# A change to a kernel

A Trainium2 kernel in raw Bass. Each change is traced through the code before it is run; then its result is given, and at the end why.

## The inputs

From the reference program:

~~~python
kernel_name = 'mk_lm_tower_d2_tok_ids256_r4_55a10f'
~~~

The reference program's inputs, by name, type and shape:

~~~text
x: int32 [8, 1024]
L0_tok_emb1: float32 [128, 64]
L0_tok_emb2: float32 [128, 64]
L0_tok_W: float32 [64, 128]
L0_tok_b: float32 [64]
L0_ffn_W1: float32 [64, 256]
L0_ffn_b1: float32 [256]
L0_ffn_Wg: float32 [256, 8]
L0_ffn_bg: float32 [8]
L0_ffn_Wd: float32 [8, 256, 64]
L0_ffn_bd: float32 [8, 64]
L1_attn_w1: float32 [128, 64]
L1_attn_b1: float32 [128]
L1_attn_wd: float32 [128, 1, 5]
L1_attn_bd: float32 [128]
L1_attn_gamma: float32 [128]
L1_attn_beta: float32 [128]
L1_attn_rmean: float32 [128]
L1_attn_rvar: float32 [128]
L1_attn_A: float32 [128]
L1_attn_Bm: float32 [128, 8]
L1_attn_Cm: float32 [128, 8]
L1_attn_Dv: float32 [128]
L1_attn_w2: float32 [64, 128]
L1_attn_b2: float32 [64]
L1_ffn_Wr: float32 [64, 64]
L1_ffn_br: float32 [64]
L1_ffn_W1: float32 [64, 64, 128]
L1_ffn_b1: float32 [64, 128]
L1_ffn_W2: float32 [64, 128, 64]
L1_ffn_b2: float32 [64, 64]
~~~

## The kernel

This version passes the check below. Parts that the changes do not touch are left out, as marked.

~~~python
from contextlib import ExitStack
import concourse.bass as bass
from concourse import mybir
ALU = mybir.AluOpType
ACT = mybir.ActivationFunctionType
AX = mybir.AxisListType.X
F32 = mybir.dt.float32
BF16 = mybir.dt.bfloat16
F16 = mybir.dt.float16
I32 = mybir.dt.int32
U32 = mybir.dt.uint32
P = 128
D = 64
SEQS, SEQ = 8, 1024
T = SEQ // P
HALVES = 2
PAIRS = SEQS // 2 // HALVES
TH = SEQS * T // HALVES
VOCAB = 128
HID = 256
CH = HID // P
E8 = 8
TAPS = 5
STATE = 8
EX = 64
HID2 = 128
TOP = 2
# ... lines 28 to 30 left out
GROUP = 4
GROUPS = BLOCKS // GROUP
SLOTS = BLOCKS * P
W65 = D + 1
PARTS = 3
# ... lines 36 to 38 left out
def lm_tower(nc, a, out):
    ctx = ExitStack()
    with ctx:
        def sb(name, shape, dt=F32):
            return ctx.enter_context(nc.sbuf_tensor(name, shape, dt))
        def sem(name):
            return ctx.enter_context(nc.semaphore(name))
# ... lines 46 to 48 left out
        table_parts = sb("table_parts", [VOCAB, 3, 2, D], BF16)
        ffn_w1 = sb("ffn_w1", [P, PARTS, HID], BF16)
        ffn_b1 = sb("ffn_b1", [P, CH])
        ffn_wg = sb("ffn_wg", [P, CH, E8])
        ffn_bg = sb("ffn_bg", [P, E8])
        ffn_wd = sb("ffn_wd", [P, CH, E8, D])
        ffn_bd = sb("ffn_bd", [T * E8, T, D])
        ssm_w1t = sb("ssm_w1t", [P, PARTS, P], BF16)
        ssm_col = sb("ssm_col", [P, 8])
        ssm_taps = sb("ssm_taps", [P, TAPS])
        ssm_bc = sb("ssm_bc", [P, 2, STATE])
        ssm_bn = sb("ssm_bn", [P, 6])
        ssm_w2bc = sb("ssm_w2bc", [P, D])
        ssm_w2d = sb("ssm_w2d", [P, D])
        ssm_b2 = sb("ssm_b2", [P, D])
        moe_wr = sb("moe_wr", [P, PARTS, EX], BF16)
        moe_br = sb("moe_br", [P, EX])
# ... lines 66 to 68 left out
        ident = sb("ident", [P, P])
        ident16 = sb("ident16", [P, P], F16)
        before = sb("before", [P, P], BF16)
# ... lines 72 to 74 left out
        rank_e8 = sb("rank_e8", [P, E8])
        idx_all = sb("idx_all", [P, 2, TH * P], BF16)
        h_all = sb("h_all", [P, HALVES * TH, D])
        xn_all = sb("xn_all", [P, HALVES * TH, 2 * D], F16)
        top_val = sb("top_val", [P, HALVES * TH, TOP])
        top_idx = sb("top_idx", [P, HALVES * TH, TOP])
        hots = sb("hots", [P, 2, 2, SEQ], BF16)
        hot = [hots[:, s, :, :] for s in range(2)]
        h = [sb(f"h{s}", [P, T, D]) for s in range(2)]
        xca = sb("xca", [P, EX * (TH + 1) // 2])
        xc, acc = (xca[:, k * T * D:(k + 1) * T * D].rearrange("p (t d) -> p t d", d=D) for k in range(2))
        seg_keep = xca[:, :].bitcast(BF16).rearrange("p (e t) -> p e t", e=EX)
        stat = sb("stat", [P, 6, T])
        stat_i = sb("stat_i", [P, T], I32)
        xn = [sb(f"xn{s}", [P, T, W65]) for s in range(2)]
        xs = [sb(f"xs{s}", [P, T, 4, D], F16) for s in range(2)]
        xt = [sb(f"xt{s}", [P, SEQ], F16) for s in range(2)]
# ... lines 92 to 98 stand in the diff
        fd = [sb(f"fd{s}", [P, T, E8]) for s in range(2)]
        fe = [sb(f"fe{s}", [P, T, E8]) for s in range(2)]
        selt = [sb(f"selt{s}", [T * E8, P]) for s in range(2)]
        pad = TAPS // 2
        up = sb("up", [P, 2, EX * (TH + 1) // 2])
        gst = sb("gst", [P, 2, EX * (TH + 1) // 2])
# ... lines 105 to 110 stand in the diff
            used[0] += cols
            return v if dt == F32 else v.bitcast(dt)
        emb, emb_t, tok_w = early(VOCAB, 2 * D), early(2 * D, VOCAB), early(D, 2 * D)
        tok_b, tok_wt, ssm_w2 = early(P, D), early(2 * D, D), early(D, P)
        ssm_w1 = early(P, 2 * D)
        table = early(VOCAB, 2 * D).rearrange("p (k d) -> p k d", k=2)
        ids = early(SEQS * T, P, I32)
        used[0] = EX * (TH + 1) // 2
# ... lines 119 to 126 left out
        yconv = [ht[:, s, 0, :] for s in range(2)]
        ysilu = [ht[:, s, 1, :] for s in range(2)]
# ... lines 129 to 151 left out
        wide = [ctx.enter_context(nc.psum_tensor(f"wide{i}", [P, 512], F32)) for i in range(4)]
        trp = [ctx.enter_context(nc.psum_tensor(f"trp{i}", [P, 512], F32)) for i in range(2)]
        outp = [ctx.enter_context(nc.psum_tensor(f"outp{i}", [P, 512], F32)) for i in range(2)]
# ... lines 155 to 174 left out
        hot_ready, xn_ready, ctx_done = sem("hot_ready"), sem("xn_ready"), sem("ctx_done")
        fd_ready, selp_ready, d_done = sem("fd_ready"), sem("selp_ready"), sem("d_done")
        conv_done, scan_done = sem("conv_done"), sem("scan_done")
        tok_mm, tr_ready, s_ready, pv_done = sem("tok_mm"), sem("tr_ready"), sem("s_ready"), sem("pv_done")
        h_ready, flog_ready, d_ready = sem("h_ready"), sem("flog_ready"), sem("d_ready")
        selt_mm, bd_ready, u_ready = sem("selt_mm"), sem("bd_ready"), sem("u_ready")
        mout_ready, rlog_ready = sem("mout_ready"), sem("rlog_ready")
        tanh_done, xt_ready, exp_done = sem("tanh_done"), sem("xt_ready"), sem("exp_done")
        gelu_done, fexp_done, selt_done = sem("gelu_done"), sem("fexp_done"), sem("selt_done")
        silu1_done, silu2_done, xn_saved = sem("silu1_done"), sem("silu2_done"), sem("xn_saved")
# ... lines 185 to 194 left out
        w1_loaded, w1_split, b2_loaded, split_step = sem("w1_loaded"), sem("w1_split"), sem("b2_loaded"), sem("split_step")
        out_ready, out_stored = sem("out_ready"), sem("out_stored")
        N_SETUP_LOADS = 27
        LN = ("attention", "experts8", "ssm", "router")
        TR = 2 * (3 + len(LN) - 1)
# ... lines 200 to 207 stand in the diff
            return row(v).to_broadcast([n, v.shape[0]])
        class Group:
            def __init__(self, i, n):
                self.i, self.n = i, n
# ... lines 212 to 215 left out
        def experts(eng, half, g):
            at = slice(g.n, g.n + 1) if g.i is None else bass.ds(g.i * 2 + g.n, 1)
# ... lines 218 to 236 left out
        def alone(eng):
            eng.sem_inc(waits_passed, 1)
# ... lines 239 to 326 left out
        def _(pool):
# ... lines 328 to 344 left out
            pool.tensor_tensor(ssm_bn[:, 5:6], ssm_bn[:, 4:5], ssm_bn[:, 3:4], ALU.pow).then_inc(bn_rstd, 1)
            at = 0
            for c in range(EX // STAGE_E):
                pool.wait_ge(w1_loaded, 32 * (c + 1))
                for part in range(PARTS):
# ... lines 350 to 352 left out
                    pool.wait_ge(split_step, at)
                    if part < PARTS - 1:
                        pool.tensor_tensor(moe_w1f, moe_w1f, dst, ALU.subtract).then_inc(split_step, 1)
                        at += 1
                        pool.wait_ge(split_step, at)
                pool.sem_inc(w1_split, 1)
            for half in range(HALVES):
                pool.wait_ge(rows_ready, half + 1)
                pool.wait_ge(xn_saved, 2 * PAIRS * (half + 1))
                if half == 0:
                    pool.wait_ge(zero_stored, 16 * HALVES * (SLOTS * D // P // (TH * D)))
                for t in range(TH):
                    for k in range(TOP):
                        pool.indirect_dma_start(
                            out=xs_dram[half][:, :],
                            out_offset=bass.IndirectOffsetOnAxis(ap=rows[half][:, k, t:t + 1], axis=0),
                            in_=xn_all[:, half * TH + t, :], in_offset=None).then_inc(scattered[half], 16)
            for half in range(HALVES):
                if half == 0:
                    pool.wait_ge(scattered[1], 16 * TOP * TH)
# ... lines 373 to 381 left out
        def _(act):
            act.wait_ge(setup_t, 5)
            act.activation(emb_t[:, :], trp[0][:, 0:P], ACT.Copy).then_inc(setup_c, 1)
            act.activation(tok_wt[:, :], trp[0][:, P:P + D], ACT.Copy).then_inc(setup_c, 1)
            act.activation(ssm_w1f, trp[0][:, 2 * P:3 * P], ACT.Copy).then_inc(setup_c, 1)
            act.activation(moe_b1[:, :], trp[0][:, 3 * P:3 * P + EX], ACT.Copy).then_inc(setup_c, 1)
            act.wait_ge(w_loaded, 16 * N_SETUP_LOADS)
            act.activation(ssm_bn[:, 2:3], ssm_col[:, 6:7], ACT.Exp).then_inc(decay_ready, 1)
            def evacuate(it, half, stage, s):
                for k, dst in enumerate((xt, xt_high, xt_low) if stage == 0 else (xt,)):
# ... lines 392 to 435 stand in the diff
                with act.Fori(0, PAIRS) as it:
                    main(it, half)
                for k in range(4):
                    act.wait_ge(cnt_mm, 4 * half + k + 1)
                    bank = (trp + outp)[k]
                    act.activation(cnt[:, 16 * k:16 * (k + 1), 1:TH + 1],
                                   bank[:, :].rearrange("p (e t) -> p e t", t=TH), ACT.Copy).then_inc(cnt_ready, 1)
                act.wait_ge(gdiff_ready, half + 1)
                act.activation(gates[:, half * TH:(half + 1) * TH, 2], gates[:, half * TH:(half + 1) * TH, 2],
                               ACT.Exp).then_inc(gexp_done, 1)
            for half in range(HALVES):
                def turned(g):
                    u = parity(g)
                    act.wait_ge(xbt_mm, g + (half * GROUPS + 1))
                    act.activation(xbt[:, u, :], trp[u][:, 0:GROUP * P // 2].bitcast(F16), ACT.Copy).then_inc(xbt_ready, 1)
                def hidden(g):
# ... lines 452 to 454 left out
                    for j, e in enumerate(es):
                        last = act.activation(hbt[:, u, j * P:(j + 1) * P], wide[u][:, j * P:(j + 1) * P], ACT.Relu,
                                              bias=moe_b1[:, bass.ds(e, 1)])
                    last.then_inc(hb_ready, 1)
                pipeline(act, turned, hidden)
        @block.tensor
        def _(pe):
            pe.wait_ge(consts, 9)
            pe.wait_ge(w_loaded, 16 * N_SETUP_LOADS)
            pe.transpose(trp[0][:, 0:P], emb[:, :], ident[:, :]).then_inc(setup_t, 1)
            pe.transpose(trp[0][:, P:P + D], tok_w[:, :], ident[0:D, 0:D]).then_inc(setup_t, 1)
            pe.transpose(trp[0][:, 2 * P:3 * P], ssm_w1[:, :], ident[:, :]).then_inc(setup_t, 1)
            pe.transpose(trp[1][:, 0:D], ssm_w2[:, :], ident[0:D, 0:D]).then_inc(setup_t, 1)
            pe.transpose(trp[0][:, 3 * P:3 * P + EX], moe_b1r, ident[0:EX, 0:EX]).then_inc(setup_t, 1)
            pe.wait_ge(setup_c, 2)
            for k in range(2):
                pe.matmul(outp[k][:, 0:D], emb_t[k * D:(k + 1) * D, :], tok_wt[k * D:(k + 1) * D, :],
                          start=True, stop=True).then_inc(table_mm, 1)
            pe.wait_ge(table_ready, 1)
            pe.wait_ge(setup_c, 4)
# ... lines 475 to 481 stand in the diff
                        pe.wait_ge(xt_ready, count(it, half, TR, n - 1))
                    alone(pe)
                    for t in range(T):
                        first = (1, 0, 2)[k]
                        rows_ = xs[s][:, t, first:first + 2, :].rearrange("p k d -> p (k d)")
                        last = pe.transpose(trp[n % 2][:, :].bitcast(F16)[:, t * P:(t + 1) * P], rows_, ident16[:, :])
                    last.then_inc(tr_ready, 1)
            def xt_there(it, half, stage, s):
                pe.wait_ge(xt_ready, count(it, half, TR, tr_index(stage, s) + (3 if stage == 0 else 1)))
            def by_parts(out_, weights, moving, weights_move=False):
                for part in range(PARTS):
                    w = weights(part)
# ... lines 494 to 592 stand in the diff
                pe.wait_ge(picks_ready, half + 1)
                for k in range(4):
                    pe.matmul((trp + outp)[k][:, :], ones[:, :],
                              picks[:, :, 16 * k:16 * (k + 1)].rearrange("p t e -> p e t"),
                              start=True, stop=True).then_inc(cnt_mm, 1)
                for k in range(4):
                    pe.matmul(wide[k][:, :], before[:, :], picks[:, 8 * k:8 * (k + 1), :].rearrange("p t e -> p (t e)"),
                              start=True, stop=True).then_inc(place_mm, 1)
                pe.wait_ge(eb_ready, half + 1)
                pe.matmul(outp[0][0:1, 0:BLOCKS], eb[:, :], ident[:, 0:BLOCKS], start=True, stop=True).then_inc(expert_mm, 1)
            pe.wait_ge(expert_ready, HALVES)
            pe.wait_ge(moe_loaded, 16)
            pe.wait_ge(w1_split, EX // STAGE_E)
            even_group = pe.alloc_register("even_group")
            odd_group = [None]
            for half in range(HALVES):
                before_ = half * GROUPS
                def turn(g):
# ... lines 611 to 616 left out
                    for j in range(GROUP):
                        last = pe.transpose(trp[u][:, 0:GROUP * P // 2].bitcast(F16)[:, j * P:(j + 1) * P], xb[:, u, j, :], ident16[:, :])
                    last.then_inc(xbt_mm, 1)
                def up_projection(g):
# ... lines 621 to 631 left out
                    last.then_inc(hb_mm, 1)
# ... lines 633 to 643 left out
        def _(dve):
            at = [0]
            base = [None]
            def step(ins):
                at[0] += 1
                ins.then_inc(dve_step, 1)
                dve.wait_ge(dve_step, at[0] if base[0] is None else base[0] + at[0])
# ... lines 651 to 692 left out
            dve.sem_inc(table_ready, 1)
# ... lines 694 to 701 left out
            dve.sem_inc(setup_done, 2)
            def bc(ap, shape):
                return ap.to_broadcast(shape)
            SH = [P, T, D]
            def layernorm(src, s):
                alone(dve)
                step(dve.tensor_reduce(stat[:, 0, :], src, AX, ALU.add))
                step(dve.tensor_scalar(stat[:, 0, :], stat[:, 0, :], 1.0 / D, None, ALU.mult))
                step(dve.tensor_tensor(xc[:, :, :], src, bc(stat[:, 0, :].unsqueeze(2), SH), ALU.subtract))
                step(dve.tensor_tensor(xn[s][:, :, 0:D], xc[:, :, :], xc[:, :, :], ALU.mult))
                step(dve.tensor_reduce(stat[:, 1, :], xn[s][:, :, 0:D], AX, ALU.add))
                step(dve.tensor_scalar(stat[:, 1, :], stat[:, 1, :], 1.0 / D, LN_EPS, ALU.mult, ALU.add))
                step(dve.tensor_scalar(stat_i[:, :], stat[:, 1, :].bitcast(I32), 1, None, ALU.arith_shift_right))
                step(dve.tensor_scalar(stat[:, 2, :].bitcast(I32), stat_i[:, :], -1.0, float(RSQRT_SEED), ALU.mult, ALU.add))
                for _ in range(3):
                    step(dve.scalar_tensor_tensor(stat[:, 3, :], stat[:, 2, :], -0.5, stat[:, 2, :], ALU.mult, ALU.mult))
                    step(dve.tensor_tensor(stat[:, 3, :], stat[:, 3, :], stat[:, 1, :], ALU.mult))
                    step(dve.scalar_tensor_tensor(stat[:, 2, :], stat[:, 3, :], 1.5, stat[:, 2, :], ALU.add, ALU.mult))
                step(dve.tensor_tensor(xn[s][:, :, 0:D], xc[:, :, :], bc(stat[:, 2, :].unsqueeze(2), SH), ALU.mult))
            def split(stage, s):
                step(dve.tensor_copy(xs[s][:, :, 1, :], xn[s][:, :, 0:D]))
                step(dve.tensor_tensor(xs[s][:, :, 2, :], xn[s][:, :, 0:D], xs[s][:, :, 1, :], ALU.subtract))
                if stage == 0:
# ... lines 725 to 730 stand in the diff
                    dve.sem_inc(hot_ready, 1)
                for s in range(2):
# ... lines 733 to 805 stand in the diff
                if half == 1:
                    dve.wait_ge(w1_split, EX // STAGE_E)
                for s in range(2):
                    step(dve.memset(up[:, s, 0:pad], 0.0))
                    step(dve.memset(up[:, s, pad + SEQ:2 * pad + SEQ], 0.0))
                looped(PAIRS, DVE_MAIN, lambda it, half=half: main(it, half))
                tiles = slice(half * TH, (half + 1) * TH)
                OH = [P, TH, EX]
                for k in range(TOP):
# ... lines 815 to 817 left out
                dve.sem_inc(picks_ready, 1)
                step(dve.tensor_tensor(gates[:, tiles, 2], top_val[:, tiles, 1], top_val[:, tiles, 0], ALU.subtract))
                dve.sem_inc(gdiff_ready, 1)
# ... lines 821 to 833 left out
                dve.sem_inc(eb_ready, 1)
# ... lines 835 to 849 left out
                dve.sem_inc(rows_ready, 1)
# ... lines 851 to 860 left out
                dve.sem_inc(expert_ready, 1)
            for u in range(2):
                dve.sem_inc(yb_stored[u], 16)
                dve.sem_inc(yb_ready, 1)
            dve.wait_ge(b2_loaded, 16)
            for half in range(HALVES):
                def results(g):
# ... lines 868 to 871 left out
                    for j, e in enumerate(es):
                        last = dve.tensor_tensor(yb[:, u, j, :], outp[u][:, j * D:(j + 1) * D],
                                                 moe_b2[:, bass.ds(e, 1), :].rearrange("p a n -> p (a n)"), ALU.add)
                    last.then_inc(yb_ready, 1)
                pipeline(dve, results)
            for g in range(SEQS):
                half, t0 = g * T // TH, g * T % TH
                tiles = slice(g * T, (g + 1) * T)
                dve.wait_ge(gathered[g], 16 * TOP * T)
                for k in range(TOP):
                    y = yg[half][:, k, t0:t0 + T, :]
# ... lines 883 to 889 stand in the diff
    from concourse import mybir as _mybir
    from concourse.bass_utils import run_bass_kernel_spmd as _run
    nc = _bacc.Bacc("TRN2", target_bir_lowering=False, num_devices=1)
    arrays, handles = {}, {}
# ... lines 894 to 897 left out
    result = nc.dram_tensor("out_0", (SEQS, SEQ, D), F32, kind="ExternalOutput").ap()
# ... lines 899 to 901 left out
~~~

## The check

Each version is built for the chip and then run in the instruction-level simulator with its race detector on. The run must end, and the outputs must be finite and agree with the reference within bounds. A version can fail by a data race, a semaphore race, a deadlock, NaN or inf, wrong values, a read of memory that it has not written, or a refusal by the build. The simulator fills memory that was never written with NaN and refuses most reads of bytes that still belong to an earlier tile.

## Change 1, to the kernel above

~~~diff
--- before.py
+++ after.py
@@ -92,7 +92,6 @@
         xt_high, xt_low = ([hots[:, s, k, :].bitcast(F16) for s in range(2)] for k in range(2))
         ering = sb("ering", [P, 4, 512])
         ht = sb("ht", [P, 2, CH, SEQ])
-        dtmp = ering[:, 0:2, :].rearrange("p a (e d) -> p a e d", d=D)
         gate = sb("gate", [P, 8, T, E8])
         gate1 = sb("gate1", [P, 4, T])
         selp = [sb(f"selp{s}", [P, T, E8]) for s in range(2)]
@@ -105,6 +104,7 @@
         lg = [up[:, s, pad:pad + T * EX].rearrange("p (t e) -> p t e", e=EX) for s in range(2)]
         v8 = [sb(f"v8{s}", [P, T, 8]) for s in range(2)]
         i8 = [sb(f"i8{s}", [P, T, 8], U32) for s in range(2)]
+        dtmp = [gst[:, s, 0:SEQ].rearrange("p (a e d) -> p a e d", a=2, d=D) for s in range(2)]
         used = [0]
         def early(rows_, cols, dt=F32):
             v = gst[0:rows_, used[0] // (EX * (TH + 1) // 2), used[0] % (EX * (TH + 1) // 2):][:, 0:cols]
@@ -200,8 +200,11 @@
         SJ = 2 * 2 * T
         def count(it, half, n, k):
             return it * n + (half * PAIRS * n + k)
+        ORDER = ((0, 0), (0, 1), (1, 0), (2, 0), (1, 1), (2, 1), (3, 0), (3, 1))
+        HALF = T // 2
         def tr_index(stage, s):
-            return 3 * s if stage == 0 else 6 + 2 * (stage - 1) + s
+            at = ORDER.index((stage, s))
+            return 3 * at if at < 2 else at + 4
         def row(v):
             return v.rearrange("(a n) -> a n", a=1)
         def bcast_rows(v, n):
@@ -392,44 +395,66 @@
                     n = tr_index(stage, s) + k
                     act.wait_ge(tr_ready, count(it, half, TR, n + 1))
                     act.activation(dst[s][:, :], trp[n % 2][:, :].bitcast(F16), ACT.Copy).then_inc(xt_ready, 1)
+            def tanh(it, half, s):
+                act.wait_ge(tok_mm, count(it, half, 2, s + 1))
+                act.activation(h[s][:, :, :].rearrange("p t d -> p (t d)"), outp[s][:, :], ACT.Tanh).then_inc(tanh_done, 1)
+            def exponentials(it, half, s, first, last):
+                for j in range(s * 2 * T + first, s * 2 * T + last):
+                    act.wait_ge(s_ready, count(it, half, SJ, j + 1))
+                    if j >= 4:
+                        act.wait_ge(pv_done, count(it, half, SJ, j - 3))
+                    act.activation(ering[:, j % 4, :], wide[j % 4][:, :], ACT.Exp, scale=D ** -0.5).then_inc(exp_done, 1)
+            def gelu(it, half, s):
+                for c in range(CH):
+                    for g in range(2):
+                        q = (s * CH + c) * 2 + g
+                        act.wait_ge(h_ready, count(it, half, 8, q + 1))
+                        act.activation(ht[:, s, c, g * 512:(g + 1) * 512], wide[q % 4][:, :], ACT.Gelu,
+                                       bias=ffn_b1[:, c:c + 1]).then_inc(gelu_done, 1)
+            def gate_exp(it, half, s):
+                act.wait_ge(fd_ready, count(it, half, 2, s + 1))
+                act.activation(fe[s][:, :, :], fd[s][:, :, :], ACT.Exp).then_inc(fexp_done, 1)
+            def selection(it, half, s):
+                act.wait_ge(selt_mm, count(it, half, 2, s + 1))
+                act.activation(selt[s][:, :], outp[s][0:T * E8, 64:64 + P], ACT.Copy).then_inc(selt_done, 1)
+            def silu1(it, half, s):
+                for g in range(2):
+                    act.wait_ge(u_ready, count(it, half, 4, s * 2 + g + 1))
+                    act.activation(up[:, s, pad + g * 512:pad + (g + 1) * 512], wide[s * 2 + g][:, :], ACT.Silu,
+                                   bias=ssm_col[:, 0:1]).then_inc(silu1_done, 1)
+            def silu2(it, half, s):
+                act.wait_ge(conv_done, count(it, half, 2, s + 1))
+                act.activation(ysilu[s], yconv[s], ACT.Silu, bias=ssm_bn[:, 1:2], scale=ssm_bn[:, 0:1]).then_inc(silu2_done, 1)
+            def save_rows(it, half, s):
+                act.activation(xn_all[:, bass.ds((it * 2 + (half * 2 * PAIRS + s)) * T, T), :], xs[s][:, :, 1:3, :].rearrange("p t k d -> p t (k d)"),
+                               ACT.Copy).then_inc(xn_saved, 1)
             def main(it, half):
-                for s in range(2):
-                    act.wait_ge(tok_mm, count(it, half, 2, s + 1))
-                    act.activation(h[s][:, :, :].rearrange("p t d -> p (t d)"), outp[s][:, :], ACT.Tanh).then_inc(tanh_done, 1)
-                for s in range(2):
-                    evacuate(it, half, 0, s)
-                    for i in range(2 * T):
-                        j = s * 2 * T + i
-                        act.wait_ge(s_ready, count(it, half, SJ, j + 1))
-                        if j >= 4:
-                            act.wait_ge(pv_done, count(it, half, SJ, j - 3))
-                        act.activation(ering[:, j % 4, :], wide[j % 4][:, :], ACT.Exp, scale=D ** -0.5).then_inc(exp_done, 1)
-                for s in range(2):
-                    evacuate(it, half, 1, s)
-                    for c in range(CH):
-                        for g in range(2):
-                            q = (s * CH + c) * 2 + g
-                            act.wait_ge(h_ready, count(it, half, 8, q + 1))
-                            act.activation(ht[:, s, c, g * 512:(g + 1) * 512], wide[q % 4][:, :], ACT.Gelu,
-                                           bias=ffn_b1[:, c:c + 1]).then_inc(gelu_done, 1)
-                for s in range(2):
-                    act.wait_ge(fd_ready, count(it, half, 2, s + 1))
-                    act.activation(fe[s][:, :, :], fd[s][:, :, :], ACT.Exp).then_inc(fexp_done, 1)
-                    act.wait_ge(selt_mm, count(it, half, 2, s + 1))
-                    act.activation(selt[s][:, :], outp[s][0:T * E8, 64:64 + P], ACT.Copy).then_inc(selt_done, 1)
-                for s in range(2):
-                    evacuate(it, half, 2, s)
-                    for g in range(2):
-                        act.wait_ge(u_ready, count(it, half, 4, s * 2 + g + 1))
-                        act.activation(up[:, s, pad + g * 512:pad + (g + 1) * 512], wide[s * 2 + g][:, :], ACT.Silu,
-                                       bias=ssm_col[:, 0:1]).then_inc(silu1_done, 1)
-                for s in range(2):
-                    act.wait_ge(conv_done, count(it, half, 2, s + 1))
-                    act.activation(ysilu[s], yconv[s], ACT.Silu, bias=ssm_bn[:, 1:2], scale=ssm_bn[:, 0:1]).then_inc(silu2_done, 1)
-                for s in range(2):
-                    evacuate(it, half, 3, s)
-                    act.activation(xn_all[:, bass.ds((it * 2 + (half * 2 * PAIRS + s)) * T, T), :], xs[s][:, :, 1:3, :].rearrange("p t k d -> p t (k d)"),
-                                   ACT.Copy).then_inc(xn_saved, 1)
+                tanh(it, half, 0)
+                tanh(it, half, 1)
+                evacuate(it, half, 0, 0)
+                exponentials(it, half, 0, 0, 2 * T)
+                evacuate(it, half, 0, 1)
+                evacuate(it, half, 1, 0)
+                gelu(it, half, 0)
+                exponentials(it, half, 1, 0, 2)
+                gate_exp(it, half, 0)
+                exponentials(it, half, 1, 2, T + 3)
+                selection(it, half, 0)
+                exponentials(it, half, 1, T + 3, 2 * T)
+                evacuate(it, half, 2, 0)
+                silu1(it, half, 0)
+                evacuate(it, half, 1, 1)
+                gelu(it, half, 1)
+                gate_exp(it, half, 1)
+                silu2(it, half, 0)
+                selection(it, half, 1)
+                evacuate(it, half, 2, 1)
+                silu1(it, half, 1)
+                evacuate(it, half, 3, 0)
+                save_rows(it, half, 0)
+                silu2(it, half, 1)
+                evacuate(it, half, 3, 1)
+                save_rows(it, half, 1)
             act.wait_ge(setup_done, 1)
             act.wait_ge(bd_loaded, 16 * (2 * CH + T))
             for half in range(HALVES):
@@ -475,7 +500,7 @@
             pe.wait_ge(setup_done, 1)
             pe.wait_ge(bd_loaded, 16 * (2 * CH + T))
             def transposes(it, half, stage, s):
-                pe.wait_ge(xn_ready, count(it, half, 8, stage * 2 + s + 1))
+                pe.wait_ge(xn_ready, count(it, half, 8, ORDER.index((stage, s)) + 1))
                 for k in range(3 if stage == 0 else 1):
                     n = tr_index(stage, s) + k
                     if n >= 2:
@@ -494,99 +519,122 @@
                     last = pe.matmul(out_, moving if weights_move else w, w if weights_move else moving,
                                      start=(part == 0), stop=(part == PARTS - 1))
                 return last
+            def embedding(it, half, s):
+                pe.wait_ge(hot_ready, count(it, half, 2, s + 1))
+                for t in range(T):
+                    for k in range(2):
+                        for part in range(3):
+                            last = pe.matmul(outp[s][:, t * D:(t + 1) * D], hot[s][:, k, t * P:(t + 1) * P],
+                                             table_parts[:, part, k, :], start=(k + part == 0), stop=(k + part == 3))
+                last.then_inc(tok_mm, 1)
+            def scores(it, half, s, i):
+                j = s * 2 * T + i
+                if j >= 4:
+                    pe.wait_ge(exp_done, count(it, half, SJ, j - 3))
+                m, g = i % T, i // T
+                pe.matmul(wide[j % 4][:, :], xt[s][:, m * P:(m + 1) * P], xt_high[s][:, g * 512:(g + 1) * 512],
+                          start=True, stop=False)
+                pe.matmul(wide[j % 4][:, :], xt[s][:, m * P:(m + 1) * P], xt_low[s][:, g * 512:(g + 1) * 512],
+                          start=False, stop=True).then_inc(s_ready, 1)
+            def weighted(it, half, s, i):
+                j = s * 2 * T + i
+                m, g = i % T, i // T
+                pe.wait_ge(exp_done, count(it, half, SJ, j + 1))
+                if m == 0 and g == 1:
+                    pe.wait_ge(ctx_done, count(it, half, 4, s * 2 + 1))
+                for n in range(4):
+                    last = pe.matmul(outp[s][:, n * W65:(n + 1) * W65], ering[:, j % 4, n * P:(n + 1) * P],
+                                     xn[s][:, m, :], start=(m == 0 and n == 0), stop=(m == T - 1),
+                                     skip_group_check=True)
+                last.then_inc(pv_done, 1)
+            def attention(it, half, s, between):
+                lag = 2
+                for i in range(2 * T + lag):
+                    if i < 2 * T:
+                        scores(it, half, s, i)
+                    if i >= lag:
+                        weighted(it, half, s, i - lag)
+                        between(i - lag)
+            def hidden_layer(it, half, s):
+                transposes(it, half, 1, s)
+                xt_there(it, half, 1, s)
+                if s == 1:
+                    pe.wait_ge(silu1_done, count(it, half, 4, 2))
+                for c in range(CH):
+                    for g in range(2):
+                        q = (s * CH + c) * 2 + g
+                        by_parts(wide[q % 4][:, :], lambda part: ffn_w1[:, part, c * P:(c + 1) * P],
+                                 xt[s][:, g * 512:(g + 1) * 512]).then_inc(h_ready, 1)
+                pe.wait_ge(gelu_done, count(it, half, 8, 4 * (s + 1)))
+                for t in range(T):
+                    for c in range(CH):
+                        last = pe.matmul(outp[s][:, t * E8:(t + 1) * E8], ht[:, s, c, t * P:(t + 1) * P],
+                                         ffn_wg[:, c, :], start=(c == 0), stop=(c == CH - 1))
+                last.then_inc(flog_ready, 1)
+            def expert_layer(it, half, s, t):
+                if t >= 2:
+                    pe.wait_ge(d_done, count(it, half, 2 * T, s * T + t - 1))
+                for c in range(CH):
+                    last = pe.matmul(trp[t % 2][:, :], ht[:, s, c, t * P:(t + 1) * P],
+                                     ffn_wd[:, c, :, :].rearrange("p e d -> p (e d)"), start=(c == 0), stop=(c == CH - 1))
+                last.then_inc(d_ready, 1)
+            def selection_turned(it, half, s):
+                pe.wait_ge(selp_ready, count(it, half, 2, s + 1))
+                alone(pe)
+                pe.transpose(outp[s][0:T * E8, 64:64 + P], selp[s][:, :, :].rearrange("p t e -> p (t e)"), ident[:, :]).then_inc(selt_mm, 1)
+            def expert_biases(it, half, s):
+                pe.wait_ge(selt_done, count(it, half, 2, s + 1))
+                pe.matmul(outp[s][:, :], selt[s][:, :], ffn_bd[:, :, :].rearrange("p t d -> p (t d)"),
+                          start=True, stop=True).then_inc(bd_ready, 1)
+            def ssm_in(it, half, s):
+                transposes(it, half, 2, s)
+                xt_there(it, half, 2, s)
+                for g in range(2):
+                    by_parts(wide[s * 2 + g][:, :], lambda part: ssm_w1t[:, part, :],
+                             xt[s][:, g * 512:(g + 1) * 512]).then_inc(u_ready, 1)
+            def ssm_out(it, half, s):
+                pe.wait_ge(scan_done, count(it, half, 2, s + 1))
+                for t in range(T):
+                    pe.matmul(outp[s][:, t * D:(t + 1) * D], gst[:, s, t * P:(t + 1) * P], ssm_w2bc[:, :],
+                              start=True, stop=False)
+                    last = pe.matmul(outp[s][:, t * D:(t + 1) * D], ysilu[s][:, t * P:(t + 1) * P], ssm_w2d[:, :],
+                                     start=False, stop=True)
+                last.then_inc(mout_ready, 1)
+            def router(it, half, s):
+                transposes(it, half, 3, s)
+                xt_there(it, half, 3, s)
+                for t in range(T):
+                    last = by_parts(outp[s][:, t * EX:(t + 1) * EX], lambda part: moe_wr[:, part, :],
+                                    xt[s][:, t * P:(t + 1) * P], weights_move=True)
+                last.then_inc(rlog_ready, 1)
             def main(it, half):
-                for s in range(2):
-                    pe.wait_ge(hot_ready, count(it, half, 2, s + 1))
-                    for t in range(T):
-                        for k in range(2):
-                            for part in range(3):
-                                last = pe.matmul(outp[s][:, t * D:(t + 1) * D], hot[s][:, k, t * P:(t + 1) * P],
-                                                 table_parts[:, part, k, :], start=(k + part == 0), stop=(k + part == 3))
-                    last.then_inc(tok_mm, 1)
-                for s in range(2):
-                    transposes(it, half, 0, s)
-                    xt_there(it, half, 0, s)
-                    def scores(i):
-                        j = s * 2 * T + i
-                        if j >= 4:
-                            pe.wait_ge(exp_done, count(it, half, SJ, j - 3))
-                        m, g = i % T, i // T
-                        pe.matmul(wide[j % 4][:, :], xt[s][:, m * P:(m + 1) * P], xt_high[s][:, g * 512:(g + 1) * 512],
-                                  start=True, stop=False)
-                        pe.matmul(wide[j % 4][:, :], xt[s][:, m * P:(m + 1) * P], xt_low[s][:, g * 512:(g + 1) * 512],
-                                  start=False, stop=True).then_inc(s_ready, 1)
-                    def weighted(i):
-                        j = s * 2 * T + i
-                        m, g = i % T, i // T
-                        pe.wait_ge(exp_done, count(it, half, SJ, j + 1))
-                        if m == 0 and g == 1:
-                            pe.wait_ge(ctx_done, count(it, half, 4, s * 2 + 1))
-                        for n in range(4):
-                            last = pe.matmul(outp[s][:, n * W65:(n + 1) * W65], ering[:, j % 4, n * P:(n + 1) * P],
-                                             xn[s][:, m, :], start=(m == 0 and n == 0), stop=(m == T - 1),
-                                             skip_group_check=True)
-                        last.then_inc(pv_done, 1)
-                    lag = 2
-                    for i in range(2 * T + lag):
-                        if i < 2 * T:
-                            scores(i)
-                        if i >= lag:
-                            weighted(i - lag)
-                for s in range(2):
-                    transposes(it, half, 1, s)
-                    xt_there(it, half, 1, s)
-                    for c in range(CH):
-                        for g in range(2):
-                            q = (s * CH + c) * 2 + g
-                            if q >= 4:
-                                pe.wait_ge(gelu_done, count(it, half, 8, q - 3))
-                            by_parts(wide[q % 4][:, :], lambda part: ffn_w1[:, part, c * P:(c + 1) * P],
-                                     xt[s][:, g * 512:(g + 1) * 512]).then_inc(h_ready, 1)
-                pe.wait_ge(gelu_done, count(it, half, 8, 8))
-                for s in range(2):
-                    for t in range(T):
-                        for c in range(CH):
-                            last = pe.matmul(outp[s][:, t * E8:(t + 1) * E8], ht[:, s, c, t * P:(t + 1) * P],
-                                             ffn_wg[:, c, :], start=(c == 0), stop=(c == CH - 1))
-                    last.then_inc(flog_ready, 1)
-                for s in range(2):
-                    for t in range(T):
-                        q = s * T + t
-                        if q >= 4:
-                            pe.wait_ge(d_done, count(it, half, 2 * T, q - 3))
-                        for c in range(CH):
-                            last = pe.matmul(wide[q % 4][:, :], ht[:, s, c, t * P:(t + 1) * P],
-                                             ffn_wd[:, c, :, :].rearrange("p e d -> p (e d)"), start=(c == 0), stop=(c == CH - 1))
-                        last.then_inc(d_ready, 1)
-                    pe.wait_ge(selp_ready, count(it, half, 2, s + 1))
-                    alone(pe)
-                    pe.transpose(outp[s][0:T * E8, 64:64 + P], selp[s][:, :, :].rearrange("p t e -> p (t e)"), ident[:, :]).then_inc(selt_mm, 1)
-                    pe.wait_ge(selt_done, count(it, half, 2, s + 1))
-                    pe.matmul(outp[s][:, :], selt[s][:, :], ffn_bd[:, :, :].rearrange("p t d -> p (t d)"),
-                              start=True, stop=True).then_inc(bd_ready, 1)
-                for s in range(2):
-                    transposes(it, half, 2, s)
-                    xt_there(it, half, 2, s)
-                    if s == 0:
-                        pe.wait_ge(d_done, count(it, half, 2 * T, 2 * T))
-                    for g in range(2):
-                        by_parts(wide[s * 2 + g][:, :], lambda part: ssm_w1t[:, part, :],
-                                 xt[s][:, g * 512:(g + 1) * 512]).then_inc(u_ready, 1)
-                for s in range(2):
-                    pe.wait_ge(scan_done, count(it, half, 2, s + 1))
-                    for t in range(T):
-                        pe.matmul(outp[s][:, t * D:(t + 1) * D], gst[:, s, t * P:(t + 1) * P], ssm_w2bc[:, :],
-                                  start=True, stop=False)
-                        last = pe.matmul(outp[s][:, t * D:(t + 1) * D], ysilu[s][:, t * P:(t + 1) * P], ssm_w2d[:, :],
-                                         start=False, stop=True)
-                    last.then_inc(mout_ready, 1)
-                for s in range(2):
-                    transposes(it, half, 3, s)
-                    xt_there(it, half, 3, s)
-                    for t in range(T):
-                        last = by_parts(outp[s][:, t * EX:(t + 1) * EX], lambda part: moe_wr[:, part, :],
-                                        xt[s][:, t * P:(t + 1) * P], weights_move=True)
-                    last.then_inc(rlog_ready, 1)
+                embedding(it, half, 0)
+                embedding(it, half, 1)
+                transposes(it, half, 0, 0)
+                xt_there(it, half, 0, 0)
+                attention(it, half, 0, lambda i: None)
+                transposes(it, half, 0, 1)
+                hidden_layer(it, half, 0)
+                xt_there(it, half, 0, 1)
+                def beside(i):
+                    if i % 2 == 1:
+                        expert_layer(it, half, 0, i // 2)
+                    if i == T:
+                        selection_turned(it, half, 0)
+                    if i == T + 2:
+                        expert_biases(it, half, 0)
+                attention(it, half, 1, beside)
+                ssm_in(it, half, 0)
+                hidden_layer(it, half, 1)
+                for t in range(T):
+                    expert_layer(it, half, 1, t)
+                selection_turned(it, half, 1)
+                expert_biases(it, half, 1)
+                ssm_out(it, half, 0)
+                ssm_in(it, half, 1)
+                router(it, half, 0)
+                ssm_out(it, half, 1)
+                router(it, half, 1)
             for half in range(HALVES):
                 with pe.Fori(0, PAIRS) as it:
                     main(it, half)
@@ -725,6 +773,75 @@
                     step(dve.tensor_copy(xs[s][:, :, 0, :], xs[s][:, :, 1, :]))
                     step(dve.tensor_copy(xs[s][:, :, 3, :], xs[s][:, :, 2, :]))
                 dve.sem_inc(xn_ready, 1)
+            def context(it, half, s, g):
+                dve.wait_ge(pv_done, count(it, half, SJ, s * 2 * T + (g + 1) * T))
+                o = outp[s][:, 0:4 * W65].rearrange("p (t d) -> p t d", d=W65)
+                step(dve.reciprocal(stat[:, 4, 0:4], o[:, :, D]))
+                step(dve.tensor_tensor(xc[:, 0:4, :], o[:, :, 0:D], bc(stat[:, 4, 0:4].unsqueeze(2), [P, 4, D]), ALU.mult))
+                dve.sem_inc(ctx_done, 1)
+                step(dve.tensor_tensor(h[s][:, 4 * g:4 * g + 4, :], h[s][:, 4 * g:4 * g + 4, :], xc[:, 0:4, :], ALU.add))
+            G = [P, T, E8]
+            def expert_gate(it, half, s):
+                dve.wait_ge(flog_ready, count(it, half, 2, s + 1))
+                lo = outp[s][:, 0:T * E8].rearrange("p (t e) -> p t e", e=E8)
+                step(dve.tensor_tensor(gate[:, 0, :, :], lo, bc(ffn_bg[:, :].unsqueeze(1), G), ALU.add))
+                step(dve.tensor_reduce(gate1[:, 0, :], gate[:, 0, :, :], AX, ALU.max))
+                step(dve.tensor_tensor(fd[s][:, :, :], gate[:, 0, :, :], bc(gate1[:, 0, :].unsqueeze(2), G), ALU.subtract))
+                dve.sem_inc(fd_ready, 1)
+                step(dve.tensor_scalar(gate[:, 1, :, :], fd[s][:, :, :], 0.0, None, ALU.is_equal))
+                step(dve.tensor_tensor(gate[:, 1, :, :], gate[:, 1, :, :], bc(rank_e8[:, :].unsqueeze(1), G), ALU.mult))
+                step(dve.tensor_reduce(gate1[:, 1, :], gate[:, 1, :, :], AX, ALU.max))
+                step(dve.tensor_tensor(gate[:, 2, :, :], gate[:, 1, :, :], bc(gate1[:, 1, :].unsqueeze(2), G), ALU.is_equal))
+                dve.wait_ge(fexp_done, count(it, half, 2, s + 1))
+                step(dve.tensor_reduce(gate1[:, 2, :], fe[s][:, :, :], AX, ALU.add))
+                step(dve.reciprocal(gate1[:, 3, :], gate1[:, 2, :]))
+                step(dve.tensor_tensor(selp[s][:, :, :], gate[:, 2, :, :], bc(gate1[:, 3, :].unsqueeze(2), G), ALU.mult))
+                dve.sem_inc(selp_ready, 1)
+            def select(it, half, s, tiles):
+                for t in tiles:
+                    dve.wait_ge(d_ready, count(it, half, 2 * T, s * T + t + 1))
+                    step(dve.tensor_tensor(dtmp[s][:, t % 2, :, :], trp[t % 2][:, :].rearrange("p (e d) -> p e d", d=D),
+                                           bc(selp[s][:, t, :].unsqueeze(2), [P, E8, D]), ALU.mult))
+                    dve.sem_inc(d_done, 1)
+                    step(dve.tensor_reduce(acc[:, t, :], dtmp[s][:, t % 2, :, :].rearrange("p e d -> p d e"), AX, ALU.add))
+            def add_experts(it, half, s):
+                step(dve.tensor_tensor(h[s][:, :, :], h[s][:, :, :], acc[:, :, :], ALU.add))
+                dve.wait_ge(bd_ready, count(it, half, 2, s + 1))
+                step(dve.tensor_tensor(h[s][:, :, :], outp[s][:, :].rearrange("p (t d) -> p t d", d=D), h[s][:, :, :], ALU.add))
+            def convolution(it, half, s):
+                dve.wait_ge(silu1_done, count(it, half, 4, 2 * s + 2))
+                step(dve.tensor_scalar(yconv[s], up[:, s, 0:SEQ], ssm_taps[:, 0:1], None, ALU.mult))
+                for k in range(1, TAPS):
+                    step(dve.scalar_tensor_tensor(yconv[s], up[:, s, k:k + SEQ], ssm_taps[:, k:k + 1], yconv[s], ALU.mult, ALU.add))
+                dve.sem_inc(conv_done, 1)
+            def scan(it, half, s):
+                dve.wait_ge(silu2_done, count(it, half, 2, s + 1))
+                step(dve.tensor_tensor_scan(gst[:, s, 0:SEQ], bc(ssm_bn[:, 2:3], [P, SEQ]), ysilu[s], 0.0, ALU.mult, ALU.add))
+                dve.sem_inc(scan_done, 1)
+            def stream_tiles(it, half, s):
+                return bass.ds((it * 2 + (half * 2 * PAIRS + s)) * T, T)
+            def add_ssm(it, half, s):
+                tiles = stream_tiles(it, half, s)
+                dve.wait_ge(mout_ready, count(it, half, 2, s + 1))
+                step(dve.tensor_tensor(h[s][:, :, :], outp[s][:, :].rearrange("p (t d) -> p t d", d=D), h[s][:, :, :], ALU.add))
+                step(dve.tensor_tensor(h_all[:, tiles, :], h[s][:, :, :], bc(ssm_b2[:, :].unsqueeze(1), SH), ALU.add))
+                layernorm(h_all[:, tiles, :], s)
+                split(3, s)
+            def top_two(it, half, s):
+                tiles = stream_tiles(it, half, s)
+                dve.wait_ge(rlog_ready, count(it, half, 2, s + 1))
+                step(dve.tensor_tensor(lg[s][:, :, :], outp[s][:, :].rearrange("p (t e) -> p t e", e=EX),
+                                       bc(moe_br[:, :].unsqueeze(1), [P, T, EX]), ALU.add))
+                alone(dve)
+                for t in range(T):
+                    last = dve.max(v8[s][:, t, :], lg[s][:, t, :])
+                step(last)
+                alone(dve)
+                for t in range(T):
+                    last = dve.max_index(i8[s][:, t, :], v8[s][:, t, :], lg[s][:, t, :])
+                step(last)
+                step(dve.tensor_copy(top_val[:, tiles, :], v8[s][:, :, 0:TOP]))
+                step(dve.tensor_copy(top_idx[:, tiles, :], i8[s][:, :, 0:TOP]))
             def main(it, half):
                 for s in range(2):
                     step(dve.tensor_scalar(hot[s][:, :, :], idx_all[:, :, bass.ds((it * 2 + s) * SEQ, SEQ)], iota_p[:, 0:1], None, ALU.is_equal))
@@ -733,73 +850,34 @@
                     dve.wait_ge(tanh_done, count(it, half, 2, s + 1))
                     layernorm(h[s][:, :, :], s)
                     split(0, s)
-                for s in range(2):
-                    for g in range(2):
-                        dve.wait_ge(pv_done, count(it, half, SJ, s * 2 * T + (g + 1) * T))
-                        o = outp[s][:, 0:4 * W65].rearrange("p (t d) -> p t d", d=W65)
-                        step(dve.reciprocal(stat[:, 4, 0:4], o[:, :, D]))
-                        step(dve.tensor_tensor(acc[:, 0:4, :], o[:, :, 0:D], bc(stat[:, 4, 0:4].unsqueeze(2), [P, 4, D]), ALU.mult))
-                        dve.sem_inc(ctx_done, 1)
-                        step(dve.tensor_tensor(h[s][:, 4 * g:4 * g + 4, :], h[s][:, 4 * g:4 * g + 4, :], acc[:, 0:4, :], ALU.add))
-                    layernorm(h[s][:, :, :], s)
-                    split(1, s)
-                G = [P, T, E8]
-                for s in range(2):
-                    dve.wait_ge(flog_ready, count(it, half, 2, s + 1))
-                    lo = outp[s][:, 0:T * E8].rearrange("p (t e) -> p t e", e=E8)
-                    step(dve.tensor_tensor(gate[:, 0, :, :], lo, bc(ffn_bg[:, :].unsqueeze(1), G), ALU.add))
-                    step(dve.tensor_reduce(gate1[:, 0, :], gate[:, 0, :, :], AX, ALU.max))
-                    step(dve.tensor_tensor(fd[s][:, :, :], gate[:, 0, :, :], bc(gate1[:, 0, :].unsqueeze(2), G), ALU.subtract))
-                    dve.sem_inc(fd_ready, 1)
-                    step(dve.tensor_scalar(gate[:, 1, :, :], fd[s][:, :, :], 0.0, None, ALU.is_equal))
-                    step(dve.tensor_tensor(gate[:, 1, :, :], gate[:, 1, :, :], bc(rank_e8[:, :].unsqueeze(1), G), ALU.mult))
-                    step(dve.tensor_reduce(gate1[:, 1, :], gate[:, 1, :, :], AX, ALU.max))
-                    step(dve.tensor_tensor(gate[:, 2, :, :], gate[:, 1, :, :], bc(gate1[:, 1, :].unsqueeze(2), G), ALU.is_equal))
-                    dve.wait_ge(fexp_done, count(it, half, 2, s + 1))
-                    step(dve.tensor_reduce(gate1[:, 2, :], fe[s][:, :, :], AX, ALU.add))
-                    step(dve.reciprocal(gate1[:, 3, :], gate1[:, 2, :]))
-                    step(dve.tensor_tensor(selp[s][:, :, :], gate[:, 2, :, :], bc(gate1[:, 3, :].unsqueeze(2), G), ALU.mult))
-                    dve.sem_inc(selp_ready, 1)
-                    for t in range(T):
-                        dve.wait_ge(d_ready, count(it, half, 2 * T, s * T + t + 1))
-                        step(dve.tensor_tensor(dtmp[:, t % 2, :, :], wide[t % 4][:, :].rearrange("p (e d) -> p e d", d=D),
-                                               bc(selp[s][:, t, :].unsqueeze(2), [P, E8, D]), ALU.mult))
-                        dve.sem_inc(d_done, 1)
-                        step(dve.tensor_reduce(acc[:, t, :], dtmp[:, t % 2, :, :].rearrange("p e d -> p d e"), AX, ALU.add))
-                    step(dve.tensor_tensor(h[s][:, :, :], h[s][:, :, :], acc[:, :, :], ALU.add))
-                    dve.wait_ge(bd_ready, count(it, half, 2, s + 1))
-                    step(dve.tensor_tensor(h[s][:, :, :], outp[s][:, :].rearrange("p (t d) -> p t d", d=D), h[s][:, :, :], ALU.add))
-                    layernorm(h[s][:, :, :], s)
-                    split(2, s)
-                for s in range(2):
-                    dve.wait_ge(silu1_done, count(it, half, 4, 2 * s + 2))
-                    step(dve.tensor_scalar(yconv[s], up[:, s, 0:SEQ], ssm_taps[:, 0:1], None, ALU.mult))
-                    for k in range(1, TAPS):
-                        step(dve.scalar_tensor_tensor(yconv[s], up[:, s, k:k + SEQ], ssm_taps[:, k:k + 1], yconv[s], ALU.mult, ALU.add))
-                    dve.sem_inc(conv_done, 1)
-                for s in range(2):
-                    dve.wait_ge(silu2_done, count(it, half, 2, s + 1))
-                    step(dve.tensor_tensor_scan(gst[:, s, 0:SEQ], bc(ssm_bn[:, 2:3], [P, SEQ]), ysilu[s], 0.0, ALU.mult, ALU.add))
-                    dve.sem_inc(scan_done, 1)
-                for s in range(2):
-                    tiles = bass.ds((it * 2 + (half * 2 * PAIRS + s)) * T, T)
-                    dve.wait_ge(mout_ready, count(it, half, 2, s + 1))
-                    step(dve.tensor_tensor(h[s][:, :, :], outp[s][:, :].rearrange("p (t d) -> p t d", d=D), h[s][:, :, :], ALU.add))
-                    step(dve.tensor_tensor(h_all[:, tiles, :], h[s][:, :, :], bc(ssm_b2[:, :].unsqueeze(1), SH), ALU.add))
-                    layernorm(h_all[:, tiles, :], s)
-                    split(3, s)
-                for s in range(2):
-                    tiles = bass.ds((it * 2 + (half * 2 * PAIRS + s)) * T, T)
-                    dve.wait_ge(rlog_ready, count(it, half, 2, s + 1))
-                    step(dve.tensor_tensor(lg[s][:, :, :], outp[s][:, :].rearrange("p (t e) -> p t e", e=EX),
-                                           bc(moe_br[:, :].unsqueeze(1), [P, T, EX]), ALU.add))
-                    for t in range(T):
-                        alone(dve)
-                        step(dve.max(v8[s][:, t, :], lg[s][:, t, :]))
-                        alone(dve)
-                        step(dve.max_index(i8[s][:, t, :], v8[s][:, t, :], lg[s][:, t, :]))
-                    step(dve.tensor_copy(top_val[:, tiles, :], v8[s][:, :, 0:TOP]))
-                    step(dve.tensor_copy(top_idx[:, tiles, :], i8[s][:, :, 0:TOP]))
+                for g in range(2):
+                    context(it, half, 0, g)
+                layernorm(h[0][:, :, :], 0)
+                split(1, 0)
+                expert_gate(it, half, 0)
+                select(it, half, 0, range(HALF))
+                context(it, half, 1, 0)
+                select(it, half, 0, range(HALF, T))
+                add_experts(it, half, 0)
+                layernorm(h[0][:, :, :], 0)
+                split(2, 0)
+                context(it, half, 1, 1)
+                layernorm(h[1][:, :, :], 1)
+                split(1, 1)
+                convolution(it, half, 0)
+                expert_gate(it, half, 1)
+                select(it, half, 1, range(HALF))
+                scan(it, half, 0)
+                select(it, half, 1, range(HALF, T))
+                add_experts(it, half, 1)
+                layernorm(h[1][:, :, :], 1)
+                split(2, 1)
+                add_ssm(it, half, 0)
+                convolution(it, half, 1)
+                top_two(it, half, 0)
+                scan(it, half, 1)
+                add_ssm(it, half, 1)
+                top_two(it, half, 1)
             dve.wait_ge(bd_loaded, 16 * (2 * CH + T))
             for half in range(HALVES):
                 dve.wait_ge(idx_loaded, 32 * (half + 1))
@@ -883,7 +961,7 @@
                     step(dve.tensor_tensor(y, y, bc(gates[:, tiles, k].unsqueeze(2), SH), ALU.mult))
                     step(dve.tensor_tensor(h_all[:, tiles, :], h_all[:, tiles, :], y, ALU.add))
                 dve.sem_inc(out_ready, 1)
-DVE_MAIN = 288
+DVE_MAIN = 260
 def kernel(**inputs):
     import numpy as _np
     import concourse.bacc as _bacc
~~~

### Trace

1. Hunks in order.
- `dtmp` leaves `ering` and becomes two views of `gst[:, s, 0:SEQ]`.
- `ORDER`, `HALF` and a new `tr_index` are added.
- ACT `main` is cut into helpers and interleaved across the streams.
- PE `transposes` waits on `xn_ready` through `ORDER`; PE `main` is interleaved. `expert_layer` moves from `wide[q % 4]` to `trp[t % 2]`.
- DVE `main` is cut and reordered. `context` uses `xc` instead of `acc`; `top_two` batches `max` and `max_index`.
- `DVE_MAIN` goes from 288 to 260.

2. Do the three engines agree on numbering? `ORDER` gives `tr_index` (0,0)=0, (0,1)=3, (1,0)=6, (2,0)=7, (1,1)=8, (2,1)=9, (3,0)=10, (3,1)=11, and TR = 2*(3+3) = 12. PE calls `transposes` in exactly that order, DVE calls `split` in it, and ACT calls `evacuate` in it. The n-th increment is the one each wait means.

3. Is 260 right? Eight layernorms of 8+9+1 = 18 steps give 144. Splits give 16+4 = 20. Hot 2, context 12, gate 20, select 32, `add_experts` 4, convolution 10, scan 2, `add_ssm` 4. `top_two` has 1+1+1+2 = 5 per stream, 10 in all. The sum is 260, so `base[0] + at[0]` matches.

4. Banks `trp`: is any overwritten before it is read? `expert_layer(0, t=0)` writes `trp[0]` after `xt_there(1,0)`, which waits `xt_ready` ≥ 7, covering n=6 (trp[0]) and n=5 (trp[1]). At t=2 it waits `d_done` ≥ 1, at t=7 ≥ 6: the same-parity tile has been read. Transpose n=7 then overwrites trp[1], whose last reader is select t=7; it waits `xn_ready` ≥ 4, and `split(2, 0)` follows all of `select(0)` on DVE. In stream 1, t=0 and t=1 follow `xt_ready` ≥ 9. n=9 waits `xn_ready` ≥ 6, after `select(1)`. n=10 waits `xt_ready` ≥ 9. In the next trip, n=0 and n=1 carry no `xt_ready` wait, but `xt_there(3,0)` and `xt_there(3,1)` already waited 11 and 12. No gap.

5. Banks `wide`. `hidden_layer(0)` writes q=0..3 after `weighted` waited `exp_done` up to 16. Scores j=16 reuse wide[0] after the `gelu_done` ≥ 4 wait. `ssm_in(0)` writes wide[0..1] after `exp_done` 32. `hidden_layer(1)` rewrites all four; the removed `q >= 4` gelu wait is replaced by `silu1_done` ≥ 2 for banks 0 and 1, while 2 and 3 were last read by exponentials. `ssm_in(1)` uses wide[2..3] after `gelu_done` ≥ 8. Next trip's scores follow `scan_done` 2, which implies all four silu1 reads. The removed `d_done` wait guarded `wide` against expert tiles that no longer live there.

6. Banks `outp`. `outp[0]` takes the gate logits after `xn_ready` 3, hence after `context(0,1)`. The selection transpose overwrites after `selp_ready`, when DVE has read `lo`; the biases follow `selt_done`; `ssm_out(0)` follows `scan_done` 1, which DVE reaches after `add_experts(0)`; `router(0)` follows `xn_ready` 7, after `add_ssm(0)` read it. `outp[1]` holds attention 1 throughout, and its second group waits `ctx_done` ≥ 3, the `context(1,0)` increment. Next `embedding` waits `hot_ready`, after `top_two(1)`.

7. Does attention 1 deadlock? `weighted` i=8 needs `ctx_done` 3, so DVE must finish `select(0, 0..3)`. `beside` issues t=0..3 at i=1,3,5,7, all earlier. Those need `selp`, hence `fexp_done`: ACT runs `gate_exp(0)` after exponentials 0 and 1, whose scores PE issued first; `flog_ready` precedes attention. ACT then does exponentials 2..10 and blocks on `selt_mm`, issued after `weighted` 8. Before that point PE needs exponentials only through 8. `expert_biases` at i=10 waits `selt_done`, with exponential 10 done. DVE's `select` 4..7 gets its tiles at i=9,11,13,15, with t=4 waiting `d_done` ≥ 3. The cycle does not close.

8. The second part. `convolution(0)` needs `silu1_done` 2: PE `ssm_in(0)` waits only `xn_ready` 4, already raised. `silu2(0)` waits `conv_done` 1, given before `expert_gate(1)`; ACT's preceding `gate_exp(1)` needs `fd_ready` 2, which that gate raises before it waits `fexp_done`. `scan(0)` has `silu2_done` 1 ahead of ACT's `selection(1)`, while the last two of PE's eight expert tiles wait on DVE selects that resume after the scan. `router(0)` waits on `add_ssm(0)`, which waits `mout_ready` 1, issued earlier. `silu2(1)` waits `conv_done` 2, which precedes `top_two(0)`. Progress throughout.

9. `dtmp` in `gst`: 2*8*64 = 1024 columns of 1056. `select(0)` writes gst[0] before `scan(0)`; `select(1)` writes gst[1] while `scan(0)` writes gst[0]. Last trip's PE reads were closed by `mout_ready` in `add_ssm`. Every read of `dtmp` follows its own product. The setup views share these bytes; the printed PE and ACT reads of them precede the `d_ready` that DVE waits on. Lines 119 to 126 are unseen.

10. `acc` now carries tiles 0..3 across `context(1,0)`. That context writes `xc[:, 0:4, :]`, so `acc` survives until `add_experts`, before the layernorm. `layernorm` uses `xn[s]` as scratch: during attention 1, which reads `xn[1]`, only s=0 runs; s=1 follows `pv_done` 32.

11. `ht` and `xs`. `convolution(0)` overwrites ht[0,0] after `d_ready` 8, the last PE expert read; `silu2` writes ht[0,1] after `conv_done`. Gelu(1) touches ht[1] only. `split(1, 1)` follows the stage 0 transposes by `pv_done`; `split(3, 1)` follows `mout_ready` 2, behind (2,1) on PE. Next trip's `split(0, s)` waits `tanh_done`, behind ACT's `save_rows`. `lg[0]` lies in `up[0]`, already convolved; silu1(1) writes `up[1]`.

12. `top_two`: does one `step(last)` cover eight `max` writes? They write disjoint `v8` slices, and the Trainium skill's PSUM page calls the VectorE queue strict FIFO, so the last increment comes after the earlier ones. All `max_index` wait for it, and the copy waits for the last of those. The single trailing increment is also how `results` publishes `yb`. No stale operand between neighbours: none reads what its neighbour in the batch writes.

13. Weighing: no fault found. The riskiest new access is `expert_layer` writing `trp` beside attention, closed by `pe.wait_ge(d_done, ...)` at t ≥ 2, `xt_there` at t < 2, and `xn_ready` before the next transpose. The residual doubt is in omitted aliases of `gst`. The forecast is that the version passes.

Verdict before the run: it passes the check (chance of passing: 88 in 100).

### Result

The version passed the check.

## Why change 1 passed

A near version deadlocked:

~~~text
DeadlockException: Deadlock detected!
simulate(): machine quiescent with 7 timeline(s) still parked — deadlock:
  Core 0: ACT waits for PE, PE waits for ACT.
  The program has branches, so an instruction said to be still to come may never run.
  Core 0: ACT is stuck at I-1308 (Activation, kernel.py:419): selt_mm (Sem135) is 0 and must be >= 1. PE I-2654 (Matmult, kernel.py:584) would add 1, but comes 6 instructions after I-2646, where PE is stuck; 3 more instructions would add to it.
[cut]
~~~

From that version to this one:

~~~diff
--- before.py
+++ after.py
@@ -439,7 +439,7 @@
                 exponentials(it, half, 1, 0, 2)
                 gate_exp(it, half, 0)
-                exponentials(it, half, 1, 2, T)
+                exponentials(it, half, 1, 2, T + 3)
                 selection(it, half, 0)
-                exponentials(it, half, 1, T, 2 * T)
+                exponentials(it, half, 1, T + 3, 2 * T)
                 evacuate(it, half, 2, 0)
                 silu1(it, half, 0)
~~~

The tightest place is where ACT stops its exponentials for `selection(it, half, 0)`, which waits `selt_mm`. For stream 0 PE raises that only in `beside` at `i == T`, after `weighted` for i = 8. With `j = s * 2 * T + i` = 24, that matmul waits `exp_done` ≥ 25, so exponential 8 must come before ACT's wait.

The line `exponentials(it, half, 1, 2, T + 3)` issues 2 to 10, bringing `exp_done` to 27. Exponential 10 needs `scores` 10, issued in the same PE loop pass before `weighted` 8, and `pv_done` ≥ 23, which is `weighted` 6. So it blocks nothing. By the same count T + 1 would already cover `weighted` 8 (not run).

The near version stopped at T: exponentials 0 to 7, `exp_done` 24. ACT waited at `selt_mm` ≥ 1 with value 0, and PE stood before the transpose that adds it, as the message says. The message does not name PE's semaphore; by the code it is likely `exp_done` ≥ 25, since PE is said to wait for ACT. The three further adders fit four transposes in all: two streams, two halves.

The rule comes from the code, with the message confirming it: each queue is in order, so an increment behind a blocked wait never arrives.

The trace in hindsight. The forecast was right, and step 7 decided it: "exponentials 2..10" against "PE needs exponentials only through 8" is exactly the margin that the near version lacked. Step 13 ranks the `trp` writes as riskiest, but the nearby run broke at step 7's place.

Step 8 is false at "`ssm_in(0)` waits only `xn_ready` 4": it also waits `xt_ready` ≥ 6 in `transposes` and ≥ 8 in `xt_there`. ACT supplies these in the evacuations before `silu1(it, half, 0)`, so its conclusion stands.

The other counts recompute, 260 and the twelve `xt_ready` increments of a trip (TR) included. Step 9 is also off where it names ACT reads of the setup views: the printed ACT lines only write two of them, `emb_t` and `tok_wt`, ahead of PE's `setup_c` wait, so its conclusion stands. Step 9 left lines 119 to 126 open; the pass closes that doubt for the simulator. Step 12's completion order rests on a FIFO statement, and the pass does not settle it for the chip.

To carry over. When interleaving two streams over in-order engine queues, count for each wait placed inside a ring loop how far the other engine must get before it issues the increment, and check that everything that engine needs up to there is issued ahead of the wait.
